# PE clock warm-up on a zeroed bf16 tile ahead of the first gate product, and a three-term hi/lo float32r product in every matmul group

A Trainium2 kernel in raw Bass, reviewed for correctness before it was run.

## The reference

~~~python
import numpy as np
import jax
import jax.numpy as jnp
def _softmax(x, axis=-1):
    return jax.nn.softmax(x, axis=axis)
def _gelu(x):
    return jax.nn.gelu(x, approximate=True)
def _silu(x):
    return jax.nn.silu(x)
def _sigmoid(x):
    return jax.nn.sigmoid(x)
def _layernorm(x, axis=-1, eps=1e-05):
    m = jnp.mean(x, axis=axis, keepdims=True)
    v = jnp.var(x, axis=axis, keepdims=True)
    return (x - m) / jnp.sqrt(v + eps)
def _scatter_add(tgt, idx, src, axis=0):
    return tgt.at[idx].add(src)
def _segment_sum(src, seg, n):
    return jax.ops.segment_sum(src, seg, n)
kernel_name = 'mk_cond_resid_d1_seqx_r4_d7d879'
def setup_inputs(seed: int=0):
    np.random.seed(seed)
    _w = jnp.asarray
    def _rec_inputs():
        import jax
        import jax.numpy as jnp
        _rk = jax.random.key(seed)
        x = -0.0005207 + 1.001 * jax.random.normal(jax.random.fold_in(_rk, 1), (16, 256, 256), jnp.float32)
        _lenS = 256 - jax.random.randint(jax.random.fold_in(_rk, 7), (16,), 0, max(1, 256 // 4) + 1, jnp.int32)
        _lenS2 = 256 - jax.random.randint(jax.random.fold_in(_rk, 8), (16,), 0, max(1, 256 // 4) + 1, jnp.int32)
        fside_Bx8_0 = jax.random.uniform(jax.random.fold_in(_rk, 11), (16, 8), jnp.float32, 0.0, 0.556406)
        condB_sharedgateprob = jax.random.uniform(jax.random.fold_in(_rk, 12), (16,), jnp.float32, 0.0, 0.794948)
        return (x, fside_Bx8_0, condB_sharedgateprob)
    x, fside_Bx8_0, condB_sharedgateprob = _rec_inputs()
    def _L0_cond_setup():
        import jax, jax.numpy as jnp
        import numpy as np
        E, B, S, D, F = (8, 2, 256, 256, 1024)
        key = jax.random.key(seed)
        ks = jax.random.split(key, 9)
        sc_d = 1.0 / np.sqrt(D)
        sc_f = 1.0 / np.sqrt(F)
        hidden_states = jax.random.normal(ks[0], (B, S, D), dtype=jnp.float32)
        gating_probs = jax.nn.softmax(jax.random.normal(ks[1], (B, E), dtype=jnp.float32), axis=-1)
        shared_gate_prob = jax.nn.sigmoid(jax.random.normal(ks[2], (B, 1), dtype=jnp.float32))
        Wg = jax.random.normal(ks[3], (E, D, F), dtype=jnp.float32) * sc_d
        Wu = jax.random.normal(ks[4], (E, D, F), dtype=jnp.float32) * sc_d
        Wd = jax.random.normal(ks[5], (E, F, D), dtype=jnp.float32) * sc_f
        Sg = jax.random.normal(ks[6], (D, F), dtype=jnp.float32) * sc_d
        Su = jax.random.normal(ks[7], (D, F), dtype=jnp.float32) * sc_d
        Sd = jax.random.normal(ks[8], (F, D), dtype=jnp.float32) * sc_f
        return {'hidden_states': hidden_states, 'gating_probs': gating_probs, 'shared_gate_prob': shared_gate_prob, 'Wg': Wg, 'Wu': Wu, 'Wd': Wd, 'Sg': Sg, 'Su': Su, 'Sd': Sd}
    _L0_cond_all = _L0_cond_setup()
    _L0_cond_in = {k: v for k, v in _L0_cond_all.items() if k in ('Wg', 'Wu', 'Wd', 'Sg', 'Su', 'Sd')}
    del _L0_cond_all
    return {'x': x, 'fside_Bx8_0': fside_Bx8_0, 'condB_sharedgateprob': condB_sharedgateprob, 'L0_cond_Wg': _L0_cond_in['Wg'], 'L0_cond_Wu': _L0_cond_in['Wu'], 'L0_cond_Wd': _L0_cond_in['Wd'], 'L0_cond_Sg': _L0_cond_in['Sg'], 'L0_cond_Su': _L0_cond_in['Su'], 'L0_cond_Sd': _L0_cond_in['Sd']}
def reference(x, fside_Bx8_0, condB_sharedgateprob, L0_cond_Wg, L0_cond_Wu, L0_cond_Wd, L0_cond_Sg, L0_cond_Su, L0_cond_Sd):
    import jax
    import jax.numpy as jnp
    def _L0_cond_ref(hidden_states, gating_probs, shared_gate_prob, Wg, Wu, Wd, Sg, Su, Sd):
        import jax, jax.numpy as jnp
        import numpy as np
        E, B, S, D, F = (8, 2, 256, 256, 1024)
        h = hidden_states
        g = jnp.einsum('bsd,edf->ebsf', h, Wg)
        u = jnp.einsum('bsd,edf->ebsf', h, Wu)
        expert_outs = jnp.einsum('ebsf,efd->ebsd', jax.nn.silu(g) * u, Wd)
        expert_output = jnp.einsum('be,ebsd->bsd', gating_probs, expert_outs)
        shared = jnp.einsum('bsf,fd->bsd', jax.nn.silu(h @ Sg) * (h @ Su), Sd)
        sg = shared_gate_prob[:, :, None]
        return (1.0 - sg) * expert_output + sg * shared
    x = x + _L0_cond_ref(x, fside_Bx8_0, condB_sharedgateprob[:, None], L0_cond_Wg, L0_cond_Wu, L0_cond_Wd, L0_cond_Sg, L0_cond_Su, L0_cond_Sd)
    return x
_drawn_inputs = setup_inputs
def setup_inputs(seed=0):
    import zlib
    import numpy as np
    out = dict(_drawn_inputs(seed))
    spreads = {}
    factors = {}
    for name, (base, spread) in spreads.items():
        noise = np.random.default_rng([zlib.crc32(name.encode()), seed]).standard_normal(out[name].shape)
        drawn = base * np.exp(spread * noise) if base else spread * noise
        out[name] = jnp.asarray(drawn.astype(out[name].dtype))
    for name, factor in factors.items():
        out[name] = (out[name] * factor).astype(out[name].dtype)
    return out
~~~

## The kernel before

This version passed the check below.

~~~python
from contextlib import ExitStack
import concourse.bass as bass
from concourse import mybir
F32 = mybir.dt.float32
F32R = mybir.dt.float32r
ALU = mybir.AluOpType
ACT = mybir.ActivationFunctionType
P = 128
TOKENS = 512
S_BUFS = 2
H_BUFS = 4
def moe_kernel(nc, xT, w, probs, shared_gate, out):
    TILES, _, DC, _ = xT.shape
    EXPERTS, CHUNKS, _, W_COLS = w.shape
    BATCH, ROUTED = probs.shape
    D = DC * P
    HALVES = BATCH // TILES
    SEQ = TOKENS // HALVES
    assert EXPERTS == ROUTED + 1 and W_COLS == 3 * D and TILES % 2 == 0 and HALVES * TILES == BATCH
    UNITS = TILES * CHUNKS
    PAIRS = (TILES - 2) // 2
    FREED = 2
    LEAD = 3
    GATE = slice(0, D)
    REST = slice(D, 3 * D)
    with ExitStack() as ctx:
        def sb(name, shape, dt=F32):
            return ctx.enter_context(nc.sbuf_tensor(name, shape, dt))
        def sem(name):
            return ctx.enter_context(nc.semaphore(name))
        acc = sb("acc", [P, TILES, DC, TOKENS])
        x_hi = sb("x_hi", [P, TILES, DC, TOKENS], F32R)
        x_lo = sb("x_lo", [P, TILES, DC, TOKENS], F32R)
        w_raw = sb("w_raw", [P, CHUNKS, W_COLS])
        w_hi = sb("w_hi", [P, CHUNKS, W_COLS], F32R)
        w_lo = sb("w_lo", [P, CHUNKS, W_COLS], F32R)
        silu = sb("silu", [P, S_BUFS, TOKENS])
        h = sb("h", [P, S_BUFS, TOKENS])
        h_hi = sb("h_hi", [P, H_BUFS, TOKENS], F32R)
        h_lo = sb("h_lo", [P, H_BUFS, TOKENS], F32R)
        probs_sb = sb("probs_sb", [P, BATCH, ROUTED])
        shared_sb = sb("shared_sb", [P, BATCH])
        routed_part = sb("routed_part", [P, BATCH])
        coef = sb("coef", [P, EXPERTS * BATCH])
        warm = sb("warm", [P, 1])
        gate_ps = ctx.enter_context(nc.psum_tensor("gate_ps", [P, 2, TOKENS], F32))
        up_ps = ctx.enter_context(nc.psum_tensor("up_ps", [P, 2, TOKENS], F32))
        down_ps = ctx.enter_context(nc.psum_tensor("down_ps", [P, 2, DC, TOKENS], F32))
        w0_gate_loaded = sem("w0_gate_loaded")
        x0_loaded = [sem(f"x0_loaded{c}") for c in range(DC)]
        w_loaded = [sem(f"w_loaded{k}") for k in range(CHUNKS)]
        x_loaded = [sem(f"x_loaded{t}") for t in range(1, TILES)]
        gates_loaded = sem("gates_loaded")
        stored = sem("stored")
        w_hi_done = sem("w_hi_done")
        w_split = sem("w_split")
        w0_gate_hi_done = sem("w0_gate_hi_done")
        w0_gate_split = sem("w0_gate_split")
        x0_hi_done = [sem(f"x0_hi_done{c}") for c in range(DC)]
        x0_split = sem("x0_split")
        x_hi_done = sem("x_hi_done")
        x_split = sem("x_split")
        gate_done = sem("gate_done")
        up_done = sem("up_done")
        down_done = sem("down_done")
        silu_done = sem("silu_done")
        prod_done = sem("prod_done")
        h_hi_done = sem("h_hi_done")
        h_split = sem("h_split")
        tile_added = sem("tile_added")
        last_sums = sem("last_sums")
        last_added = sem("last_added")
        coef_steps = sem("coef_steps")
        warm_set = sem("warm_set")
        warmed = sem("warmed")
        block = ctx.enter_context(nc.Block())
        @block.sync
        def _(sp):
            def load_weights(e, k):
                sp.dma_start(w_raw[:, k, :], w[e, k]).then_inc(w_loaded[k], 16)
            def load_tokens(t):
                sp.dma_start(acc[:, t], xT[t]).then_inc(x_loaded[t - 1], 16)
            sp.dma_start(acc[:, 0, 0, :], xT[0, :, 0, :]).then_inc(x0_loaded[0], 16)
            sp.dma_start(w_raw[:, 0, GATE], w[0, 0, :, GATE]).then_inc(w0_gate_loaded, 16)
            for c in range(1, DC):
                sp.dma_start(acc[:, 0, c, :], xT[0, :, c, :]).then_inc(x0_loaded[c], 16)
            sp.dma_start(w_raw[:, 0, REST], w[0, 0, :, REST]).then_inc(w_loaded[0], 16)
            for k in range(1, CHUNKS):
                load_weights(0, k)
            for t in range(1, TILES):
                load_tokens(t)
            with sp.Fori(1, EXPERTS) as e:
                for k in range(CHUNKS):
                    sp.wait_ge(w_split, (e - 1) * CHUNKS + k + 1)
                    sp.dma_start(
                        w_raw[:, k, :], w[bass.ds(e, 1), k, :, :].rearrange("a p c -> (a p) c")
                    ).then_inc(w_loaded[k], 16)
            with sp.Fori(0, TILES - 1) as t:
                sp.wait_ge(tile_added, (EXPERTS - 1) * TILES + 1 + t)
                sp.dma_start(
                    out[bass.ds(t, 1)].rearrange("a p c n -> (a p) c n"),
                    acc[:, bass.ds(t, 1)].rearrange("p a c n -> p (a c) n"),
                ).then_inc(stored, 16)
            for c in range(DC):
                sp.wait_ge(last_added, c + 1)
                sp.dma_start(out[TILES - 1, :, c, :], acc[:, TILES - 1, c, :]).then_inc(stored, 16)
            sp.wait_ge(stored, 16 * (TILES - 1 + DC))
        @block.gpsimd
        def _(pool):
            pool.dma_start(probs_sb[:], probs.partition_broadcast(P)).then_inc(gates_loaded, 16)
            pool.dma_start(shared_sb[:], shared_gate.partition_broadcast(P)).then_inc(gates_loaded, 16)
            for t in range(1, TILES):
                pool.wait_ge(x_loaded[t - 1], 16)
                nc.gpsimd.tensor_copy(x_hi[:, t], acc[:, t]).then_inc(x_hi_done, 1)
                pool.wait_ge(x_hi_done, t)
                nc.gpsimd.tensor_tensor(
                    x_lo[:, t], acc[:, t], x_hi[:, t].bitcast(F32), ALU.subtract
                ).then_inc(x_split, 1)
        @block.tensor
        def _(pe):
            def product(out_ps, k, cols, moving_hi, moving_lo, start, stop):
                nc.tensor.matmul(out_ps, w_hi[:, k, cols], moving_hi, start=start, stop=False)
                nc.tensor.matmul(out_ps, w_hi[:, k, cols], moving_lo, start=False, stop=False)
                nc.tensor.matmul(out_ps, w_lo[:, k, cols], moving_lo, start=False, stop=False)
                return nc.tensor.matmul(out_ps, w_lo[:, k, cols], moving_hi, start=False, stop=stop)
            def tile_x(t):
                if isinstance(t, int):
                    return [(x_hi[:, t, c, :], x_lo[:, t, c, :]) for c in range(DC)]
                return [
                    tuple(x[:, bass.ds(t, 1), c, :].rearrange("p a n -> p (a n)") for x in (x_hi, x_lo))
                    for c in range(DC)
                ]
            def first_gate():
                g = gate_ps[:, 0, :]
                for c in range(DC):
                    cols = slice(c * P, (c + 1) * P)
                    if c == 0:
                        pe.wait_ge(w0_gate_hi_done, 1)
                    pe.wait_ge(x0_hi_done[c], 1)
                    nc.tensor.matmul(g, w_hi[:, 0, cols], x_hi[:, 0, c, :], start=(c == 0), stop=False)
                    pe.wait_ge(x0_split, c + 1)
                    nc.tensor.matmul(g, w_hi[:, 0, cols], x_lo[:, 0, c, :], start=False, stop=False)
                pe.wait_ge(w0_gate_split, 1)
                for c in range(DC):
                    cols = slice(c * P, (c + 1) * P)
                    nc.tensor.matmul(g, w_lo[:, 0, cols], x_lo[:, 0, c, :], start=False, stop=False)
                    last = nc.tensor.matmul(g, w_lo[:, 0, cols], x_hi[:, 0, c, :], start=False, stop=(c == DC - 1))
                last.then_inc(gate_done, 1)
            def gate_up(e, T, k, x, wait_banks=True, only_up=False):
                pe.wait_ge(w_split, e * CHUNKS + k + 1)
                sides = ((gate_ps, 0, gate_done, silu_done), (up_ps, D, up_done, prod_done))
                for ps, column0, done, used in sides[1:] if only_up else sides:
                    if wait_banks:
                        pe.wait_ge(used, T * CHUNKS + k - 1)
                    for c in range(DC):
                        cols = slice(column0 + c * P, column0 + (c + 1) * P)
                        last = product(ps[:, k % 2, :], k, cols, *x[c], start=(c == 0), stop=(c == DC - 1))
                    last.then_inc(done, 1)
            def down(T, k, parity, very_last=False):
                pe.wait_ge(h_split, T * CHUNKS + k + 1)
                for c in range(DC):
                    cols = slice(2 * D + c * P, 2 * D + (c + 1) * P)
                    last = product(
                        down_ps[:, parity, c, :], k, cols, h_hi[:, k % H_BUFS, :], h_lo[:, k % H_BUFS, :],
                        start=(k == 0), stop=(k == CHUNKS - 1),
                    )
                    if very_last and c < DC - 1:
                        last.then_inc(last_sums, 1)
                last.then_inc(down_done, 1)
            def tile(e, T, parity, x, following, wait_x=None, wait_added=True, next_expert=None):
                for k in range(CHUNKS):
                    down(T, k, parity)
                    if k < CHUNKS - 2:
                        gate_up(e, T, k + 2, x)
                        continue
                    if k == CHUNKS - 2 and wait_x is not None:
                        pe.wait_ge(x_split, wait_x)
                    if k == CHUNKS - 2 and wait_added:
                        pe.wait_ge(tile_added, T)
                    gate_up(e if next_expert is None else next_expert, T + 1, k + 2 - CHUNKS, following)
            def last_tile(e, T, parity, x):
                for k in range(CHUNKS):
                    if k == CHUNKS - 3:
                        gate_up(e, T, CHUNKS - 1, x)
                    down(T, k, parity, very_last=(k == CHUNKS - 1))
                    if k < CHUNKS - 3:
                        gate_up(e, T, k + 2, x)
            def pairs_of(e):
                with pe.Fori(0, PAIRS) as q:
                    t = 2 * q + 1
                    T = e * TILES + t
                    xs = [tile_x(t), tile_x(t + 1), tile_x(t + 2)]
                    tile(e, T, 1, xs[0], xs[1], wait_x=t + 1)
                    tile(e, T + 1, 0, xs[1], xs[2], wait_x=t + 2)
            last_t = TILES - 1
            first_gate()
            gate_up(0, 0, 0, tile_x(0), wait_banks=False, only_up=True)
            gate_up(0, 0, 1, tile_x(0), wait_banks=False)
            tile(0, 0, 0, tile_x(0), tile_x(1), wait_x=1, wait_added=False)
            with pe.Fori(0, EXPERTS - 1) as e:
                pairs_of(e)
                tile(e, e * TILES + last_t, 1, tile_x(last_t), tile_x(0), next_expert=e + 1)
                tile(e + 1, (e + 1) * TILES, 0, tile_x(0), tile_x(1))
            pairs_of(EXPERTS - 1)
            last_tile(EXPERTS - 1, (EXPERTS - 1) * TILES + last_t, 1, tile_x(last_t))
        @block.scalar
        def _(act):
            def split_weights(e, k, down_unit=None):
                act.wait_ge(w_loaded[k], (e + 1) * 16)
                if down_unit is not None:
                    act.wait_ge(down_done, down_unit + 1)
                nc.scalar.copy(w_hi[:, k, :], w_raw[:, k, :]).then_inc(w_hi_done, 1)
            def unit(T, k, first=False):
                n = T * CHUNKS + k
                act.wait_ge(gate_done, n + 1)
                if not (first and k < S_BUFS):
                    act.wait_ge(prod_done, n + 1 - S_BUFS)
                nc.scalar.activation(silu[:, k % S_BUFS, :], gate_ps[:, k % 2, :], ACT.Silu).then_inc(silu_done, 1)
                act.wait_ge(prod_done, n + 1)
                if not (first and k < H_BUFS):
                    act.wait_ge(down_done, n + 1 - H_BUFS)
                nc.scalar.copy(h_hi[:, k % H_BUFS, :], h[:, k % S_BUFS, :]).then_inc(h_hi_done, 1)
            def tile(T, first=False, splits=None):
                for k in range(CHUNKS):
                    unit(T, k, first)
                    if splits is not None:
                        splits(k)
            def first_splits(k):
                if k + LEAD < CHUNKS:
                    split_weights(0, k + LEAD)
            def late_splits(e, T_last):
                def at(k):
                    c = k + CHUNKS - FREED
                    if c < CHUNKS:
                        split_weights(e, c, T_last * CHUNKS + c)
                return at
            def early_splits(e, T_last):
                def at(k):
                    c = k - FREED
                    if c >= 0:
                        split_weights(e, c, T_last * CHUNKS + c)
                return at
            def pairs_of(e):
                with act.Fori(0, PAIRS) as q:
                    T = e * TILES + 2 * q + 1
                    tile(T)
                    tile(T + 1)
            last_t = TILES - 1
            act.wait_ge(warm_set, 1)
            nc.scalar.activation(warm[:], warm[:], ACT.Silu).then_inc(warmed, 1)
            act.wait_ge(w0_gate_loaded, 16)
            nc.scalar.copy(w_hi[:, 0, GATE], w_raw[:, 0, GATE]).then_inc(w0_gate_hi_done, 1)
            for c in range(1, DC):
                act.wait_ge(x0_loaded[c], 16)
                nc.scalar.copy(x_hi[:, 0, c, :], acc[:, 0, c, :]).then_inc(x0_hi_done[c], 1)
            act.wait_ge(w_loaded[0], 16)
            nc.scalar.copy(w_hi[:, 0, REST], w_raw[:, 0, REST]).then_inc(w_hi_done, 1)
            for k in range(1, LEAD):
                split_weights(0, k)
            tile(0, first=True, splits=first_splits)
            with act.Fori(0, EXPERTS - 1) as e:
                pairs_of(e)
                T_last = e * TILES + last_t
                tile(T_last, splits=early_splits(e + 1, T_last))
                tile(T_last + 1, splits=late_splits(e + 1, T_last))
            pairs_of(EXPERTS - 1)
            tile((EXPERTS - 1) * TILES + last_t)
        @block.vector
        def _(dve):
            def split_weights(e, k):
                dve.wait_ge(w_hi_done, e * CHUNKS + k + 1)
                nc.vector.tensor_tensor(
                    w_lo[:, k, :], w_raw[:, k, :], w_hi[:, k, :].bitcast(F32), ALU.subtract
                ).then_inc(w_split, 1)
            def add_tile(T, t, parity, half):
                if half == 0:
                    dve.wait_ge(down_done, (T + 1) * CHUNKS)
                s = slice(half * SEQ, (half + 1) * SEQ)
                if isinstance(t, int):
                    a = acc[:, t, :, s]
                else:
                    a = acc[:, bass.ds(t, 1), :, s].rearrange("p a c n -> p (a c) n")
                c = T * HALVES + half
                c = coef[:, c : c + 1] if isinstance(c, int) else coef[:, bass.ds(c, 1)]
                ins = nc.vector.scalar_tensor_tensor(a, down_ps[:, parity, :, s], c, a, ALU.mult, ALU.add)
                if half == HALVES - 1:
                    ins.then_inc(tile_added, 1)
            def unit(T, k, first=False, between=None):
                n = T * CHUNKS + k
                dve.wait_ge(up_done, n + 1)
                dve.wait_ge(silu_done, n + 1)
                if not (first and k < S_BUFS):
                    dve.wait_ge(h_split, n + 1 - S_BUFS)
                nc.vector.tensor_tensor(
                    h[:, k % S_BUFS, :], silu[:, k % S_BUFS, :], up_ps[:, k % 2, :], ALU.mult
                ).then_inc(prod_done, 1)
                if between is not None:
                    between()
                dve.wait_ge(h_hi_done, n + 1)
                nc.vector.tensor_tensor(
                    h_lo[:, k % H_BUFS, :], h[:, k % S_BUFS, :], h_hi[:, k % H_BUFS, :].bitcast(F32), ALU.subtract
                ).then_inc(h_split, 1)
            def tile(T, parity, previous=None, first=False, splits=None):
                for k in range(CHUNKS):
                    between = None
                    if previous is not None and 1 <= k <= HALVES:
                        def between(half=k - 1):
                            add_tile(T - 1, previous, 1 - parity, half)
                    unit(T, k, first, between)
                    if splits is not None:
                        splits(k)
            def first_splits(k):
                if k + LEAD < CHUNKS:
                    split_weights(0, k + LEAD)
            def late_splits(e):
                return lambda k: split_weights(e, k + CHUNKS - FREED) if k < FREED else None
            def early_splits(e):
                return lambda k: split_weights(e, k - FREED) if k >= FREED else None
            def pairs_of(e):
                with dve.Fori(0, PAIRS) as q:
                    T = e * TILES + 2 * q + 1
                    tile(T, 1, previous=2 * q)
                    tile(T + 1, 0, previous=2 * q + 1)
            def coefficients():
                dve.wait_ge(gates_loaded, 32)
                nc.vector.tensor_scalar(routed_part[:], shared_sb[:], -1.0, 1.0, ALU.mult, ALU.add).then_inc(coef_steps, 1)
                nc.vector.tensor_copy(coef[:, ROUTED * BATCH :], shared_sb[:]).then_inc(coef_steps, 1)
                dve.wait_ge(coef_steps, 2)
                for e in range(ROUTED):
                    nc.vector.tensor_tensor(coef[:, e * BATCH : (e + 1) * BATCH], probs_sb[:, :, e], routed_part[:], ALU.mult).then_inc(coef_steps, 1)
                dve.wait_ge(coef_steps, 2 + ROUTED)
            last_t = TILES - 1
            nc.vector.memset(warm[:], 0.0).then_inc(warm_set, 1)
            dve.wait_ge(x0_loaded[0], 16)
            nc.vector.tensor_copy(x_hi[:, 0, 0, :], acc[:, 0, 0, :]).then_inc(x0_hi_done[0], 1)
            for c in range(DC):
                dve.wait_ge(x0_hi_done[c], 1)
                nc.vector.tensor_tensor(
                    x_lo[:, 0, c, :], acc[:, 0, c, :], x_hi[:, 0, c, :].bitcast(F32), ALU.subtract
                ).then_inc(x0_split, 1)
            dve.wait_ge(w0_gate_hi_done, 1)
            nc.vector.tensor_tensor(
                w_lo[:, 0, GATE], w_raw[:, 0, GATE], w_hi[:, 0, GATE].bitcast(F32), ALU.subtract
            ).then_inc(w0_gate_split, 1)
            dve.wait_ge(w_hi_done, 1)
            nc.vector.tensor_tensor(
                w_lo[:, 0, REST], w_raw[:, 0, REST], w_hi[:, 0, REST].bitcast(F32), ALU.subtract
            ).then_inc(w_split, 1)
            for k in range(1, LEAD):
                split_weights(0, k)
            tile(0, 0, first=True, splits=first_splits)
            coefficients()
            with dve.Fori(0, EXPERTS - 1) as e:
                pairs_of(e)
                T_last = e * TILES + last_t
                tile(T_last, 1, previous=last_t - 1, splits=early_splits(e + 1))
                tile(T_last + 1, 0, previous=last_t, splits=late_splits(e + 1))
            pairs_of(EXPERTS - 1)
            T_last = (EXPERTS - 1) * TILES + last_t
            tile(T_last, 1, previous=last_t - 1)
            for c in range(DC):
                if c < DC - 1:
                    dve.wait_ge(last_sums, c + 1)
                else:
                    dve.wait_ge(down_done, (T_last + 1) * CHUNKS)
                for half in range(HALVES):
                    s = slice(half * SEQ, (half + 1) * SEQ)
                    a, at = acc[:, last_t, c, s], T_last * HALVES + half
                    ins = nc.vector.scalar_tensor_tensor(
                        a, down_ps[:, 1, c, s], coef[:, at : at + 1], a, ALU.mult, ALU.add
                    )
                ins.then_inc(last_added, 1)
def kernel(x, fside_Bx8_0, condB_sharedgateprob, L0_cond_Wg, L0_cond_Wu, L0_cond_Wd, L0_cond_Sg, L0_cond_Su, L0_cond_Sd):
    import numpy as np
    import concourse.bacc as bacc
    from concourse.bass_utils import run_bass_kernel_spmd
    batch, seq, d = x.shape
    routed, _, f = L0_cond_Wg.shape
    tiles, dc, chunks = batch * seq // TOKENS, d // P, f // P
    xT = np.ascontiguousarray(np.asarray(x).reshape(tiles, TOKENS, dc, P).transpose(0, 3, 2, 1))
    def up(a):
        return a.reshape(-1, dc, P, chunks, P).transpose(0, 3, 2, 1, 4).reshape(-1, chunks, P, d)
    def down(a):
        return a.reshape(-1, chunks, P, d)
    w = np.concatenate(
        [
            np.concatenate([up(np.asarray(g)), up(np.asarray(u)), down(np.asarray(dn))], axis=3)
            for g, u, dn in ((L0_cond_Wg, L0_cond_Wu, L0_cond_Wd), (L0_cond_Sg, L0_cond_Su, L0_cond_Sd))
        ]
    )
    arrays = {
        "xT": xT,
        "w": np.ascontiguousarray(w),
        "probs": np.ascontiguousarray(fside_Bx8_0),
        "shared_gate": np.ascontiguousarray(condB_sharedgateprob),
    }
    nc = bacc.Bacc("TRN2", target_bir_lowering=False, num_devices=1)
    args = [nc.dram_tensor(n, a.shape, mybir.dt.from_np(a.dtype), kind="ExternalInput").ap() for n, a in arrays.items()]
    out = nc.dram_tensor("outT", xT.shape, F32, kind="ExternalOutput").ap()
    moe_kernel(nc, *args, out)
    r = run_bass_kernel_spmd(nc, [arrays], core_ids=[0])
    got = r.results[0]["outT"]
    return np.ascontiguousarray(got.transpose(0, 3, 2, 1)).reshape(batch, seq, d)
~~~

## The change

The change cuts PE work by computing each split product as hi·hi + hi·lo + lo·hi, since the lo·lo term lies near fp32 rounding. It also issues six matmuls on a zeroed bf16 tile while the first loads are in flight, so the PE clock gate should already be opening when real work arrives. The warm-up writes a `down_ps` bank that is not needed until the second token tile, and that bank's first real matmul overwrites it.

~~~diff
--- before.py
+++ after.py
@@ -22,8 +22,9 @@
     FREED = 2
     LEAD = 3
     GATE = slice(0, D)
     REST = slice(D, 3 * D)
+    WARM_UPS = 6
     with ExitStack() as ctx:
         def sb(name, shape, dt=F32):
             return ctx.enter_context(nc.sbuf_tensor(name, shape, dt))
         def sem(name):
@@ -40,8 +41,9 @@
         h_lo = sb("h_lo", [P, H_BUFS, TOKENS], F32R)
         probs_sb = sb("probs_sb", [P, BATCH, ROUTED])
         shared_sb = sb("shared_sb", [P, BATCH])
         routed_part = sb("routed_part", [P, BATCH])
+        clock_warm = sb("clock_warm", [P, TOKENS], mybir.dt.bfloat16)
         coef = sb("coef", [P, EXPERTS * BATCH])
         warm = sb("warm", [P, 1])
         gate_ps = ctx.enter_context(nc.psum_tensor("gate_ps", [P, 2, TOKENS], F32))
         up_ps = ctx.enter_context(nc.psum_tensor("up_ps", [P, 2, TOKENS], F32))
@@ -72,8 +74,10 @@
         last_added = sem("last_added")
         coef_steps = sem("coef_steps")
         warm_set = sem("warm_set")
         warmed = sem("warmed")
+        zeros_set = sem("zeros_set")
+        clock_warmed = sem("clock_warmed")
         block = ctx.enter_context(nc.Block())
         @block.sync
         def _(sp):
             def load_weights(e, k):
@@ -120,9 +124,8 @@
         def _(pe):
             def product(out_ps, k, cols, moving_hi, moving_lo, start, stop):
                 nc.tensor.matmul(out_ps, w_hi[:, k, cols], moving_hi, start=start, stop=False)
                 nc.tensor.matmul(out_ps, w_hi[:, k, cols], moving_lo, start=False, stop=False)
-                nc.tensor.matmul(out_ps, w_lo[:, k, cols], moving_lo, start=False, stop=False)
                 return nc.tensor.matmul(out_ps, w_lo[:, k, cols], moving_hi, start=False, stop=stop)
             def tile_x(t):
                 if isinstance(t, int):
                     return [(x_hi[:, t, c, :], x_lo[:, t, c, :]) for c in range(DC)]
@@ -142,9 +145,8 @@
                     nc.tensor.matmul(g, w_hi[:, 0, cols], x_lo[:, 0, c, :], start=False, stop=False)
                 pe.wait_ge(w0_gate_split, 1)
                 for c in range(DC):
                     cols = slice(c * P, (c + 1) * P)
-                    nc.tensor.matmul(g, w_lo[:, 0, cols], x_lo[:, 0, c, :], start=False, stop=False)
                     last = nc.tensor.matmul(g, w_lo[:, 0, cols], x_hi[:, 0, c, :], start=False, stop=(c == DC - 1))
                 last.then_inc(gate_done, 1)
             def gate_up(e, T, k, x, wait_banks=True, only_up=False):
                 pe.wait_ge(w_split, e * CHUNKS + k + 1)
@@ -192,8 +194,14 @@
                     xs = [tile_x(t), tile_x(t + 1), tile_x(t + 2)]
                     tile(e, T, 1, xs[0], xs[1], wait_x=t + 1)
                     tile(e, T + 1, 0, xs[1], xs[2], wait_x=t + 2)
             last_t = TILES - 1
+            pe.wait_ge(zeros_set, 1)
+            for _ in range(WARM_UPS):
+                zero = nc.tensor.matmul(
+                    down_ps[:, 1, 0, :], clock_warm[:, 0:P], clock_warm[:], start=True, stop=True
+                )
+            zero.then_inc(clock_warmed, 1)
             first_gate()
             gate_up(0, 0, 0, tile_x(0), wait_banks=False, only_up=True)
             gate_up(0, 0, 1, tile_x(0), wait_banks=False)
             tile(0, 0, 0, tile_x(0), tile_x(1), wait_x=1, wait_added=False)
@@ -329,8 +337,9 @@
                 for e in range(ROUTED):
                     nc.vector.tensor_tensor(coef[:, e * BATCH : (e + 1) * BATCH], probs_sb[:, :, e], routed_part[:], ALU.mult).then_inc(coef_steps, 1)
                 dve.wait_ge(coef_steps, 2 + ROUTED)
             last_t = TILES - 1
+            nc.vector.memset(clock_warm[:].bitcast(F32), 0.0).then_inc(zeros_set, 1)
             nc.vector.memset(warm[:], 0.0).then_inc(warm_set, 1)
             dve.wait_ge(x0_loaded[0], 16)
             nc.vector.tensor_copy(x_hi[:, 0, 0, :], acc[:, 0, 0, :]).then_inc(x0_hi_done[0], 1)
             for c in range(DC):
~~~

## The check

The check is the build for the chip, then a run in the instruction-level simulator with its race detector on. The run must end, and the outputs must be finite and agree with the reference within bounds. The ways it can end:

A. it passes
B. a data race: two accesses to the same memory (SBUF, PSUM or DRAM) that nothing orders, a PSUM bank conflict among them
C. a semaphore race: a wait that different increments can meet, or an increment or clear that is not ordered with a wait and can change what the wait sees
D. deadlock or hang: instructions wait on each other for ever, whether the build finds the cycle, the simulator stops, or the run times out
E. NaN or inf turns up in an output or on the way
F. wrong values: finite, but they differ from the reference by more than the check allows
G. a read of memory that was never written or still holds another tile's data, or an access out of bounds
H. the build refuses the kernel: no space, an operand or instruction that the hardware rules do not allow, or a check of the builder such as low-precision accumulation
I. the chip stops the program with an error

## The review, before the run

Sizes: TILES=8, DC=2, CHUNKS=8, EXPERTS=9, BATCH=16, HALVES=2, SEQ=256.

**`clock_warm` write and read (least trusted place).** DVE writes it once with `nc.vector.memset(clock_warm[:].bitcast(F32), 0.0).then_inc(zeros_set, 1)`. PE reads it after `pe.wait_ge(zeros_set, 1)`. The semaphore has one increment and one wait, and the memset is DVE's first instruction, so nothing can block it.

The doubtful point is the bitcast from a 2-byte to a 4-byte dtype. Every earlier `.bitcast(F32)` in this kernel kept the element size. The row is 512 bf16 = 1024 bytes, which is 256 whole fp32 words, contiguous. If the view rescales its last dimension, the memset covers exactly the tile and every bf16 element reads as zero. If the view kept 512 elements, the write would run into `coef`. If the view required equal sizes, the build would stop. A rescaling view is the natural reading.

**PSUM bank `down_ps[:, 1, 0, :]`.** The warm-ups write it with `start=True, stop=True`, 512 fp32, exactly one bank. Tile 0 uses parity 0. Parity 1 is first used at T=1, where `start=(k == 0)` overwrites and restarts the written bits. Both writers are PE in program order. DVE first reads the bank in `add_tile` for T=1, after `down_done >= 16`. No other engine touches the bank during warm-up, so there is no collision and no stale sum. The warm-up values are zero anyway.

**New semaphores.** `clock_warmed` gets one increment and no wait, like the existing `warmed`. `zeros_set` has a single producer. About 45 semaphores become about 47, against the 256 on the core, of which some are reserved.

**Product without lo·lo.** The first matmul still carries `start=start`, and the returned last one still carries `stop=stop` and the completion increment. In `first_gate`, `start=(c == 0)` and `stop=(c == DC - 1)` remain on the first and last matmul. Counts of `gate_done`, `up_done`, `down_done` and `last_sums` do not change, because each hangs on the returned instruction, or for the first `gate_done` increment on the last matmul of `first_gate`. `down_done` still gains 8 per tile, so `(T + 1) * CHUNKS` is right.

**Buffers reused while PE runs faster.**
- Gate and up banks: `pe.wait_ge(used, T * CHUNKS + k - 1)` means the unit two back has been consumed. This holds at any PE speed.
- `h_hi` slots: ACT waits for `down_done >= n + 1 - H_BUFS`.
- `h_lo` slots: DVE inherits that ordering through `h_hi_done >= n + 1`.
- Weights: ACT waits for `down_done` of the last tile's unit before overwriting `w_hi`. DVE follows through `w_hi_done`, and the reload of `w_raw` waits on `w_split`.
- `down_ps`: `pe.wait_ge(tile_added, T)` still precedes reuse of a parity.

The removed matmul carried no increment, so no ordering depended on it alone. The remaining hi·lo matmul still reads `x_lo` and `h_lo` after `x_split`, `x0_split` or `h_split`.

**Space.** SBUF per partition: `acc`, `x_hi` and `x_lo` take 98304 bytes, the weights 73728, the silu and h buffers 24576, the small tensors 1220, and the new tile 1024. The total is 198852, below the roughly 208 KiB (212992) usable on trn2 that the Trainium skill's SBUF page gives. PSUM is still 2+2+4 = 8 banks.

**Operand rules.** The stationary operand is [128,128] bf16, the moving operand [128,512] bf16, and the output fp32 in one bank. Both inputs share a dtype and the groups do not mix with float32r groups.

**Numerics.** The dropped term is a product of two residuals. With about 11 mantissa bits in hi it is near 2^-24 relative, comparable with fp32 rounding. Even with an 8-bit hi it would be about 4e-6, averaged over 256 or 1024 terms with random signs. Outputs are of order 1, so a visible miss needs a very tight bound. The lo·hi and hi·lo corrections, which matter, are kept.

**Deadlock.** PE now waits first on DVE's memset, and DVE depends on nothing before it. There is no cycle.

Chances: A 88%, B 2%, C 1%, D 1%, E 1%, F 2%, G 1%, H 3%, I 1%.

Forecast: A

## The result

The version passed the check.

## Which parts matter

Each of these was run through the same check:

- the change without its part at lines 124 to 124 (from `nc.tensor.matmul(out_ps, w_lo[:, k, cols], moving_lo, start=False, sto`) of the kernel before: passed the check
- the change without its part at lines 196 to 333 (from `first_gate()`) of the kernel before: passed the check

## Why

**The dropped product.** `product` keeps three matmuls. The first carries `start=start`. The returned one is `nc.tensor.matmul(out_ps, w_lo[:, k, cols], moving_hi, start=False, stop=stop)`. The removed line sat between them, so each group still opens, closes and signals as before.

`gate_done`, `up_done`, `down_done` and `last_sums` hang on the returned instruction; only the first `gate_done` increment hangs on the last matmul of `first_gate`, which the change also keeps. `down_done` therefore still rises by 8 per tile, and waits such as `dve.wait_ge(down_done, (T + 1) * CHUNKS)` still match. Had the last line been removed instead of the third, `product` would have returned nothing for `then_inc` to attach to, and no matmul of `product` would have carried `stop`. That slip was not run.

**Numbers.** The two first-order corrections, hi·lo and lo·hi, remain. Only residual times residual is gone. The full version agreed with the reference inside the bounds. The version with that term restored in `product` also passed, so the term decides nothing here. The line removed from `first_gate` was absent in every run of the change, so restoring it was not run.

**The warm-up operand.** PE reads `clock_warm` after `pe.wait_ge(zeros_set, 1)`, and one DVE memset raises `zeros_set`. The memset goes through `clock_warm[:].bitcast(F32)`: 512 bf16 elements are 1024 bytes, or 256 fp32 words. In the simulator unwritten memory holds NaN, so zeroing only `clock_warm[:, 0:P]` would have left 384 columns of the moving operand unwritten. Leaving out the wait would have set a PE read against a DVE write with no order between them. Neither slip was run.

**The warm-up bank.** The six matmuls write `down_ps[:, 1, 0, :]`, one full bank of 512 fp32 values. Tile 0 accumulates in parity 0. Parity 1 is first used for T=1, where `start=(k == 0)` begins a new group on the same engine, later in program order. The Trainium skill's PSUM page says such a first matmul clears the bank's written bits and overwrites, so nothing from the warm-up enters a sum.

DVE first reads parity 1 in `add_tile(1, ...)`, behind `down_done >= 16`, which comes long after the warm-ups in PE order. That is why nothing needs to wait on `clock_warmed`. Issuing the same matmuls into a bank whose group was open would have destroyed the partial sum.

**Buffer reuse with shorter PE groups.** No reuse relied on the time the removed matmul took.
- For unit n = T·8 + k from n = 2 on, PE waits for `silu_done` or `prod_done` to reach n − 1. Units up to n − 2 are then consumed, and n − 2 held the same bank.
- `h_hi` slot reuse waits for `down_done >= n − 3`. `h_lo` follows through `h_hi_done`.
- `w_hi` is overwritten only after `down_done` covers its last use. `w_lo` follows through `w_hi_done`.
- `down_ps` reuse is held by `pe.wait_ge(tile_added, T)`.

**Start-up.** PE's first wait is met by DVE's first instruction, which waits for nothing, so the new wait closes no cycle.

**What the runs settle.** The full version, the version with lo·lo restored in `product`, and the version without the warm-up instructions all passed. The cut in `product` and the warm-up thus each passed the check with the other and without it.

They do not show the numerical margin or any gain in time. They also do not show directly that the bitcast view ends exactly at the tile's edge. That rests on the byte count and on the tile reading as written.

## On a chip

The simulator pass does not show that the warm-up opens the clock gate: the Trainium skill's TensorE page puts the activity window at about 3.4 µs, free-running, while six 512-column matmuls at the cold rate take about 2.6 µs. How closely the chip's float32r rounding matches the simulated one, and so the exact size of the dropped lo·lo term there, rests on nothing shown.

## The review in hindsight

The forecast of A was right. The deciding step was on the parity-1 bank: it placed the first real use at T=1, quoted `start=(k == 0)`, and put the first DVE read behind `down_done >= 16`. A second good step was noticing that the completion increments hang on the instruction `product` returns (the first gate's on the last matmul of `first_gate`), so dropping a middle matmul changes no count.

Two details were weaker than they looked. The phrase "about 11 mantissa bits in hi" is not supported by the code or by any page. The fallback to an 8-bit hi, giving about 4e-6, is an assumption too, but a more cautious one. The semaphore count of "about 45" becoming "about 47" is slightly off. The listing gives 42 before and 44 after, which changes nothing against the 256 on the core, of which some are reserved.

The bitcast was rightly named as the least trusted place, but it was closed by "the natural reading" rather than by a line. The code shows only same-size bitcasts elsewhere, so a little doubt was fair before the run.

## What to carry to other kernels

When a matmul is taken out of an accumulation group, check that the survivors still include the one with `start`, the one with `stop` and the one that carries the semaphore increment. Then check that every buffer reuse waits on a count and not on the time the removed work took. When dummy matmuls are added, check that their operand is fully written and waited for, that no group is open in the bank they dirty and no other engine's access to it, earlier or later, is left unordered with them, and that the bank is next opened by a first matmul on the same engine (on the same row tile, or behind a wait or an explicit drain) before anyone reads it.
